# A change to a kernel

A Trainium2 kernel in raw Bass. Each change is traced through the code before it is run; then its result is given, and at the end why.

## The inputs

The reference program's inputs, by name, type and shape:

~~~text
x: float32 [32, 128, 256]
ctx_1024: float32 [32, 128, 256]
g_xattn: float32 [1]
g_ffn: float32 [1]
L0_xattn_Wi: float32 [256, 256]
L0_xattn_bi: float32 [256]
L0_xattn_Wg: float32 [256, 256]
L0_xattn_bg: float32 [256]
L0_xattn_A: float32 [256, 256]
L0_xattn_Bm: float32 [256, 256]
L0_xattn_Wo: float32 [256, 256]
L0_xattn_bo: float32 [256]
L0_xattn_decay: float32 [1, 16, 1]
L0_ffn_w_shared_in: float32 [256, 512]
L0_ffn_w_shared_out: float32 [256, 256]
L0_ffn_w1_shared: float32 [256, 512]
L0_ffn_w2: float32 [8, 256, 256]
L0_ffn_w_gate: float32 [256, 8]
L0_ffn_gate_bias: float32 [8]
~~~

## The kernel

This version passes the check below. Parts that the changes do not touch are left out, as marked.

~~~python
from contextlib import ExitStack
import concourse.bass as bass
from concourse import mybir
F32 = mybir.dt.float32
F32R = mybir.dt.float32r
F16 = mybir.dt.float16
U32 = mybir.dt.uint32
I32 = mybir.dt.int32
ALU = mybir.AluOpType
ACT = mybir.ActivationFunctionType
AX_X = mybir.AxisListType.X
P = 128
B, S, D = 32, 128, 256
KC = D // P
BLOCKS = P // 32
HEADS = 16
E = 8
STEPS = 8
HALVES = 2
J = STEPS // HALVES
TOK = STEPS * B
TILES = S // STEPS
EPS = 1e-5
WARMUP = 6
PSCALE = 256.0
XSCALE = 1024.0
HEADROOM = 32768.0
TINY = 1e-30
WO, SO, SH, W1, WGATE, W2 = range(6)
POW2 = 0x7F800000
ROUND = 8388608.0
CHUNKS = ((0, 4), (4, 4), (8, 4))
DENSE = 12
IDS = 8
def chunk_of(t):
    return next(q for q, (first, n) in enumerate(CHUNKS) if first <= t < first + n)
def last_of(q):
    return CHUNKS[q][0] + CHUNKS[q][1] - 1
def blocks_of(q):
    return 4 * CHUNKS[q][1] + E - 1
def words_of(q):
    return -(-blocks_of(q) // IDS)
def duos_of(q):
    return (blocks_of(q) + 1) // 2
def duos_before(q):
    return sum(duos_of(n) for n in range(q))
MOST_BLOCKS = max(blocks_of(q) for q in range(len(CHUNKS)))
MOST_WORDS = -(-MOST_BLOCKS // IDS)
RING = 4
PIECES = [0, 8, 16, MOST_BLOCKS]
IN_RING = [[sum(1 for n in range(duos_before(q + 1)) if n % RING == r) for r in range(RING)] for q in range(len(CHUNKS))]
def gated_layer(nc, x, ctx_in, g_xattn, g_ffn, Wi, bi, Wg, bg, A, Bm, Wo, bo, decay,
                w_shared_in, w_shared_out, w1_shared, w2, w_gate, gate_bias, out):
    with ExitStack() as stack:
        def sb(name, shape, dt=F32):
            return stack.enter_context(nc.sbuf_tensor(name, shape, dt))
        def two(name, shape, dt=F32):
            return [sb(f"{name}{n}", shape, dt) for n in range(2)]
        def one(name, shape, dt=F32):
            return [sb(name, shape, dt)] * 2
        def sem(name):
            return stack.enter_context(nc.semaphore(name))
# ... lines 63 to 136 left out
        hs_s = (sb("hs_hi", [P, KC, TOK], F16), sb("hs_lo", [P, KC, TOK], F16))
        hid_s = [(sb(f"hid_hi{n}", [P, KC, TOK], F16), sb(f"hid_lo{n}", [P, KC, TOK], F16)) for n in range(2)]
        hid_rows = [sb(f"hid_rows{n}", [P, HALVES, 2, D], F16) for n in range(6)]
        acc = [raw_sq[n] for n in ("Wi", "Wg", "Bm", "A")] + [WgT, BmT, raw_sq["Wo"], raw_sq["so"]] + raw_w2
        hid_t = [raw_wide[n][:, k, :].bitcast(F16).rearrange("p (k r) -> p k r", k=2 * KC) for n in ("sh", "w1") for k in range(KC)]
        y_sb = [squares[n][:, k, :] for n in ("sh", "w1") for k in range(KC)]
        yg = [sb(f"yg{n}", [P, HALVES, 2, D]) for n in range(4)]
        zeros = sb("zeros", [P, 2 * D], F16)
        ones16 = sb("ones16", [P, P], F16)
        upper = sb("upper", [P, P], F16)
        ones8 = sb("ones8", [P, E])
        block_at = sb("block_at", [1, MOST_WORDS * IDS])
        hots = [sb(f"hots{q}", [P, 2 * n, 2, E], F16) for q, (_, n) in enumerate(CHUNKS)]
# ... lines 150 to 154 left out
        near, rounded, needed, upto, before = (sb(n, [P, E]) for n in ("near", "rounded", "needed", "upto", "before"))
# ... lines 156 to 160 left out
        mix = sb("mix", [P, TILES, HALVES, 2])
        hrows = [nc.dram_tensor(f"hrows{n}", [MOST_BLOCKS * P, 2 * D], F16).ap() for n in range(2)]
        yrows = [nc.dram_tensor(f"yrows{n}", [MOST_BLOCKS * P, D], F32).ap() for n in range(2)]
# ... lines 164 to 193 left out
        rec = [stack.enter_context(nc.psum_tensor(f"rec{n}", [P, KC, TOK], F32)) for n in range(2)]
        bank = [stack.enter_context(nc.psum_tensor(f"bank{n}", [P, 512], F32)) for n in range(6)]
# ... lines 196 to 216 left out
        gt_ready, inp_ready, cn_ready = sem("gt_ready"), sem("inp_ready"), sem("cn_ready")
# ... lines 218 to 236 left out
        zeroed = [sem("zeroed0"), sem("zeroed1")]
        prefix_done, routing, routed = sem("prefix_done"), sem("routing"), sem("routed")
        scattered = sem("scattered")
        ht_in = [sem(f"ht_in{r}") for r in range(RING)]
        duo_done, y_ready = sem("duo_done"), sem("y_ready")
        y_out = [sem(f"y_out{r}") for r in range(RING)]
        gathered = [sem(f"gathered{r}") for r in range(4)]
        first_added, combined, mix_ready = sem("first_added"), sem("combined"), sem("mix_ready")
        top_ready, ld_ready, lt_ready = sem("top_ready"), sem("ld_ready"), sem("lt_ready")
        numden, rden_ready, ex_ready, esum_ready, rsum_ready, rsg_ready = (
            sem(n) for n in ("numden_ready", "rden_ready", "ex_ready", "esum_ready", "rsum_ready", "rsg_ready"))
        top_at_ready, chosen_ready, hot_ready, hot_w_ready, picked_ready, wts_ready = (
            sem(n) for n in ("top_at_ready", "chosen_ready", "hot_ready", "hot_w_ready", "picked_ready", "wts_ready"))
# ... lines 250 to 252 left out
        pair_used = [sem(f"pair_used{k}") for k in range(E)]
        BIASES = 16 * 2
        SMALL = 16 * 4
        B_WO, B_SO, B_INP, B_GATE, B_T2, B_LG, B_COUNT = 4, 0, 2, 3, 0, 3, 1
        B_SHA, B_SHB, B_W1A, B_W1B = 0, 1, 0, 1
        B_TX = [1, 1] + [2] * (TILES - 2)
        B_PAIR = [4, 1, 2, 5, 4, 5, 5, 1]
        def flat(t3):
            return t3.rearrange("p a b -> p (a b)")
        def halves(ap):
            return ap.rearrange("p (s b j) -> p s b j", s=HALVES, b=B)
        def by_time(ap):
            return ap.rearrange("p b (j s) -> p s b j", s=HALVES)
        def step_of(t3, t):
            return t3[:, :, :].rearrange("p c (s b j) -> p c s b j", s=HALVES, b=B)[:, :, t % HALVES, :, t // HALVES]
        class Static:
            static = True
            def n(self, m):
                return m + 1
            def steps(self, m, t):
                return STEPS * m + t
            def dma(self, m):
                return 16 * (m // 2 + 1)
            def dense(self, m):
                return DENSE <= m < TILES
            def nth(self, m):
                return m - DENSE + 1
            def pairs(self, m, n):
                return E * (m - DENSE) + n + 1
            def context(self, m):
                return 16 * BLOCKS * (m // 2 + 1)
            def has(self, m):
                return 0 <= m < TILES
            def tile(self, m):
                return m
        LAST = TILES + 3
        def run(eng, iteration):
            for i in range(1, LAST):
                iteration(i, first)
        AT = ([(i, slot) for i in (8, 9, 10, 12) for slot in (0, 2, 3, 5)] + [(13, slot) for slot in (0, 1, 2, 3, 5)]
              + [(14, slot) for slot in (0, 1, 2)] + [(16, slot) for slot in range(6) for _ in range(2)])
        DUOS = {}
        for n, at in enumerate(AT):
            DUOS.setdefault(at, []).append(n)
        START = [AT[duos_before(q)][0] for q in range(len(CHUNKS))]
        COMBINE = {12: (0,), 13: (1, 2), 14: (3,), 16: (4, 5), 17: (6, 7), 18: (8, 9, 10, 11)}
        def duo_bank(n, i, slot):
            if i < TILES:
                return bank[{0: 5, 1: 3, 2: 5, 3: 4, 5: 5}[slot]][:, :]
            return flat(rec[n % 2][:, :, :])
        def duo_chunk(n):
            q = next(q for q in range(len(CHUNKS)) if n < duos_before(q + 1))
            j = n - duos_before(q)
            return q, j, min(2, blocks_of(q) - 2 * j)
        def evacuated(i, slot):
            return max(n for at, ns in DUOS.items() if at <= (i, slot) for n in ns) + 1
        first = Static()
        block = stack.enter_context(nc.Block())
        @block.sync
        def _(sp):
            def part(t2):
                return t2[:, :].rearrange("(b j) e -> b j e", j=J)
            def load_x(m, k):
                sp.dma_start(x_sb[m % 2][:, :], x_tiles[k.tile(m)]).then_inc(x_in[m % 2], 16)
            def load_xr(i, k):
                sp.dma_start(xr_sb[i % 2][:, :], x_tiles[k.tile(i)]).then_inc(xr_in[i % 2], 16)
            def load_c(m, k):
                for i in range(BLOCKS):
                    sp.dma_start(c_sb[m % 2][32 * i:32 * (i + 1), :, :], c_tiles[k.tile(m), i]).then_inc(c_in[m % 2], 16)
            def square(n, w):
                sp.dma_start(raw_sq[n][:, :, :], w.rearrange("(k p) i -> p k i", p=P)).then_inc(load[n], 16)
# ... lines 324 to 352 left out
            def turn_rows(n):
                q, j, blocks = duo_chunk(n)
                if j == 0:
                    sp.wait_ge(scattered, 16 * 4 * (last_of(q) + 1))
                if n < RING:
                    sp.wait_ge(wide_lo, 3)
                else:
                    sp.wait_ge(duo_done, n - RING + 1)
                sp.dma_start_transpose(hid_t[n % RING][:, :, 0:blocks * P],
                                       hrows[q % 2][2 * P * j:2 * P * j + blocks * P, :]).then_inc(ht_in[n % RING], 16)
            def store_y(n):
                q, j, blocks = duo_chunk(n)
                if q >= 2 and j == 0:
                    for r in range(4):
                        sp.wait_ge(gathered[r], 64 * sum(1 for t in range(last_of(q - 2) + 1) if t % 4 == r))
                sp.wait_ge(y_ready, n + 1)
                sp.dma_start(yrows[q % 2][2 * P * j:2 * P * j + blocks * P, :].rearrange("(b p) d -> p b d", p=P),
                             y_sb[n % RING].rearrange("p (b d) -> p b d", d=D)[:, 0:blocks, :]).then_inc(y_out[n % RING], 16)
            def cleared(n, piece):
                if n == 0 and piece == 0:
                    sp.wait_ge(zeros_ready, 1)
                at = slice(PIECES[piece], PIECES[piece + 1])
                sp.dma_start(hrows[n].rearrange("(b p) d -> p b d", p=P)[:, at, :],
                             zeros[:, :].unsqueeze(1).to_broadcast([P, at.stop - at.start, 2 * D])).then_inc(zeroed[n], 16)
            def store_out(t):
                sp.wait_ge(combined, t + 1)
                sp.dma_start(o_tiles[t], acc[t][:, :, :].rearrange("p s d -> p (s d)")).then_inc(out_done[t % 2], 16)
            def iteration(i, k):
                m = i + 3
                if k.has(m):
                    sp.wait_ge(xn1_ready, k.n(m - 2))
                    load_x(m, k)
                m = i + 3
                if k.has(m):
                    sp.wait_ge(turned, k.n(m - 2))
                    load_c(m, k)
                if k.has(i):
                    if k.has(i - 2):
                        sp.wait_ge(x1_ready, k.n(i - 2))
                    load_xr(i, k)
                if i <= 6:
                    cleared((i - 1) // 3, (i - 1) % 3)
                for t in COMBINE.get(i - 1, ()):
                    store_out(t)
                for slot in range(STEPS):
                    for n in DUOS.get((i, slot), ()):
                        store_y(n)
                        if n + RING < duos_before(duo_chunk(n)[0] + 1):
                            turn_rows(n + RING)
                for q in range(len(CHUNKS)):
                    if i == START[q] - 1:
                        for n in range(RING):
                            turn_rows(duos_before(q) + n)
                if k.dense(i - 3):
                    sp.wait_ge(pair_used[E - 1], k.nth(i - 3))
                    sp.dma_start(o_tiles[i - 3], acc[i - 3][:, :, :].rearrange("p s d -> p (s d)")).then_inc(out_done[(i - 3) % 2], 16)
            run(sp, iteration)
            for t in COMBINE[LAST - 1]:
                store_out(t)
            for n in range(2):
                sp.wait_ge(out_done[n], 16 * (TILES // 2))
        @block.tensor
        def _(pe):
            def transposed(dst, src):
                for kr in range(KC):
                    for kc in range(KC):
                        last = pe.transpose(dst[:, kc * D + kr * P:kc * D + (kr + 1) * P],
                                            src[:, kr, kc * P:(kc + 1) * P], ident[:, :])
                return last
            def composed(dst, right):
                for kc in range(KC):
                    for mk in range(KC):
                        last = pe.matmul(dst[:, kc * D:(kc + 1) * D], raw_sq["Wi"][:, mk, kc * P:(kc + 1) * P],
                                         right[:, mk, :], start=(kc == 0 and mk == 0), stop=(mk == KC - 1),
                                         skip_group_check=True)
                return last
            def feature_product(dst, n, acts, start, col=0, done=None):
                w_hi, w_lo = split[n]
                a_hi, a_lo = acts
# ... lines 432 to 441 left out
            def token_product(dst, w, acts, s, start):
                a_hi, a_lo = acts
                first = start
                for kc in range(KC):
                    for a, part in ((a_hi, 0), (a_hi, 1), (a_lo, 0)):
                        last = pe.matmul(dst, a[:, kc, s * P:(s + 1) * P], w(part, kc), start=first,
                                         stop=(kc == KC - 1 and a is a_lo), skip_group_check=True)
                        first = False
                return last
# ... lines 451 to 466 left out
            def pair(n, m):
                q, s = n // 2, n % 2
                last = token_product(bank[B_PAIR[n]][:, :],
                                     lambda part, kc: split["w2"][part][:, kc, 2 * q:2 * q + 2, :].rearrange("p e c -> p (e c)"),
                                     hid_s[m % 2], s, True)
                last.then_inc(pair_done[n], 1)
# ... lines 473 to 532 left out
            def inp_product(a, k):
                if not k.has(a):
                    return
                if a == 1:
                    pe.wait_ge(inp_ready, k.n(0))
                pe.wait_ge(ret_hi, k.n(a))
                pe.wait_ge(ret_lo, k.n(a))
                feature_product(bank[B_INP], "inp", ret_s[a % 2], True).then_inc(inp_done, 1)
            def gate_product(a, k):
                if not k.has(a):
                    return
                if k.has(a - 1):
                    pe.wait_ge(gt_ready, k.n(a - 1))
                if k.has(a - 3):
                    pe.wait_ge(lg_ready, k.n(a - 3))
                if (a - 1, 1) in DUOS:
                    pe.wait_ge(y_ready, evacuated(a - 1, 1))
                feature_product(bank[B_GATE], "gate", ret_s[a % 2], True).then_inc(gate_done, 1)
            def addend_bm(a, k):
                if not k.has(a):
                    return
                pe.wait_ge(bias_in, k.n(a))
                rec_flat = flat(rec[a % 2][:, :, :])
                feature_product(rec_flat, "bm", ret_s[a % 2], False).then_inc(bm_done, 1)
            def addend_a(a, k):
                if not k.has(a):
                    return
                pe.wait_ge(cn_ready, k.n(a))
                for oc in range(KC):
                    for kc in range(KC):
                        last = pe.matmul(rec[a % 2][:, oc, :], whole_a[:, kc, oc * P:(oc + 1) * P], cn[a % 2][:, kc, :],
                                         start=False, stop=(kc == KC - 1), skip_group_check=True)
                last.then_inc(ac_done, 1)
# ... lines 566 to 630 left out
            def w1_part(d, col, dst, done, k):
                if k.dense(d):
                    feature_product(dst, "w1", xn2_s[d % 2], True, col=col).then_inc(done, 1)
                    return
                for s in range(HALVES):
                    last = token_product(dst[:, s * D:(s + 1) * D], lambda part, kc: split["w1"][part][:, kc, col:col + D],
                                         xn2_s[d % 2], s, s == 0)
                last.then_inc(done, 1)
            def duos_at(i, slot):
                for n in DUOS.get((i, slot), ()):
                    if n == 0:
                        pe.wait_ge(w2_lo, E)
                    if i >= TILES:
                        pe.wait_ge(st_ready, STEPS * TILES)
                        if AT[n - 2][0] >= TILES:
                            pe.wait_ge(y_ready, n - 1)
                    elif slot == 0:
                        if (i - 1, 5) in DUOS:
                            pe.wait_ge(y_ready, evacuated(i - 1, 5))
                    elif slot == 1:
                        pe.wait_ge(lg_ready, i - 1)
                    elif slot == 2:
                        pe.wait_ge(y_ready, evacuated(i, 0))
                    elif slot == 3:
                        pe.wait_ge(x1_ready, i)
                    else:
                        pe.wait_ge(y_ready, evacuated(i, 2))
                    duo(n, duo_bank(n, i, slot))
            def iteration(i, k):
# ... lines 660 to 671 left out
                if k.dense(e):
                    pe.wait_ge(pair_used[3], k.nth(e))
                    pair(5, e)
                recurrence(i, 1, k)
# ... lines 676 to 690 left out
                if k.dense(e):
                    pe.wait_ge(pair_used[5], k.nth(e))
                    pair(6, e)
                recurrence(i, 3, k)
# ... lines 695 to 705 left out
                if k.dense(e):
                    if k.has(d):
                        pe.wait_ge(hid_ready, k.n(d))
                    pe.wait_ge(pair_used[1], k.nth(e))
                    pair(7, e)
                recurrence(i, 4, k)
# ... lines 712 to 714 left out
                if k.dense(d):
                    if k.has(c):
                        pe.wait_ge(x1_ready, k.n(c))
                    if k.dense(e):
                        pe.wait_ge(pair_used[4], k.nth(e))
                    pe.wait_ge(hid_hi, k.n(d))
                    pe.wait_ge(hid_lo, k.n(d))
# ... lines 722 to 728 left out
                if k.dense(d):
                    if k.dense(e):
                        pe.wait_ge(pair_used[7], k.nth(e))
                    pair(1, d)
                    pe.wait_ge(inp_ready, min(k.n(a), TILES))
                    if k.dense(e):
                        pe.wait_ge(pair_used[2], k.nth(e))
                    pair(2, d)
                    if (i, 2) in DUOS and i < TILES:
                        pe.wait_ge(y_ready, evacuated(i, 2))
                    if k.dense(e):
                        pe.wait_ge(pair_used[6], k.nth(e))
                    pair(3, d)
                recurrence(i, 6, k)
                x_transposed(f, k)
                addend_a(a, k)
                if k.has(c):
# ... lines 746 to 750 left out
                if k.dense(d):
                    pe.wait_ge(pair_used[0], k.nth(d))
                    pair(4, d)
                recurrence(i, 7, k)
                if k.has(c):
# ... lines 756 to 762 left out
                    if k.dense(d):
                        pe.wait_ge(pair_used[1], k.nth(d))
                    feature_product(bank[B_SHB], "sh", xn2_s[c % 2], True, col=D).then_inc(sh_done, 1)
                    if c == 0:
                        pe.wait_ge(wide_lo, 2)
                    if k.has(a):
                        pe.wait_ge(gt_ready, k.n(a))
                    else:
                        pe.wait_ge(lg_ready, k.n(d))
                    for s in range(HALVES):
                        for kc in range(KC):
                            for v in xn2_s[c % 2]:
                                last = pe.matmul(bank[B_LG][:, s * 2 * E:(s + 1) * 2 * E], v[:, kc, s * P:(s + 1) * P],
                                                 wgate_s[:, kc, :], start=(s == 0 and kc == 0 and v is xn2_s[c % 2][0]),
                                                 stop=(kc == KC - 1 and v is xn2_s[c % 2][1]), skip_group_check=True)
                    last.then_inc(lg_done, 1)
            run(pe, iteration)
        @block.scalar
        def _(act):
            def tanh_step(i, t, k):
                if k.has(i):
                    if t == 0 and k.has(i - 2):
                        act.wait_ge(wo_done, k.n(i - 2))
                    act.wait_ge(sum_done, k.steps(i, t) + 1)
                    act.activation(step_of(state[i % 2], t), step_of(rec[i % 2], t), ACT.Tanh,
                                   scale=1.0 / PSCALE).then_inc(st_ready, 1)
# ... lines 789 to 799 left out
            def bias_set(a, k):
                if not k.has(a):
                    return
                if k.static and a == 0:
                    act.wait_ge(setup_dve, 6)
                if k.static and a == 1:
                    act.wait_ge(setup_dve, 7)
                if k.has(a - 2):
                    act.wait_ge(st_ready, k.steps(a - 2, STEPS))
                act.copy(flat(rec[a % 2][:, :, :]), flat(bm_bias[:, :, :])).then_inc(bias_in, 1)
            def wo_preset(c, k):
# ... lines 811 to 817 left out
                if (c, 3) in DUOS:
                    act.wait_ge(y_ready, evacuated(c, 3))
                if k.dense(c - 2):
                    act.wait_ge(pair_used[4], k.nth(c - 2))
                act.copy(bank[B_WO][:, :].rearrange("p (s d) -> p s d", s=HALVES),
                         bo_fold[:, :].unsqueeze(1).to_broadcast([P, HALVES, D])).then_inc(wo_bias, 1)
            def ret_high(a, k):
                if not k.has(a):
                    return
                act.wait_ge(ret_ready, k.n(a))
                if k.has(a - 1):
                    act.wait_ge(bm_done, k.n(a - 1))
                act.copy(flat(ret_s[a % 2][0][:, :, :]), flat(ret[a % 2][:, :, :])).then_inc(ret_hi, 1)
            def inp_biased(a, k):
                if not k.has(a):
                    return
                act.wait_ge(inp_done, k.n(a))
                if k.has(a - 1):
                    act.wait_ge(cn_ready, k.n(a - 1))
                for kc in range(KC):
                    last = act.activation(inp[a % 2][:, kc, :], bank[B_INP][:, kc * TOK:(kc + 1) * TOK],
                                          ACT.Identity, bias=cols[:, kc:kc + 1])
                last.then_inc(inp_ready, 1)
            def gate_tanh(a, k):
                if not k.has(a):
# ... lines 843 to 870 left out
            def w2_high(e):
                act.wait_ge(load["w2"], 16 * E)
                act.wait_ge(scale_chain, 20)
                act.mul(raw_w2[e][:, :, :], raw_w2[e][:, :, :], scale[:, W2:W2 + 1]).then_inc(scaled, 1)
                act.wait_ge(scaled, e + 4)
                act.copy(split["w2"][0][:, :, e, :], raw_w2[e][:, :, :]).then_inc(ffn2_hi, 1)
# ... lines 877 to 929 left out
            tanh_step(0, 7, first)
            def y_evacuated(i, slot):
                for n in DUOS.get((i, slot), ()):
                    act.wait_ge(duo_done, n + 1)
                    if n < RING:
                        act.wait_ge(wsum_done, 3)
                    else:
                        act.wait_ge(y_out[n % RING], 16 * (n // RING))
                    cols = slice(0, duo_chunk(n)[2] * D)
                    act.copy(y_sb[n % RING][:, cols], duo_bank(n, i, slot)[:, cols]).then_inc(y_ready, 1)
            def y_evacuated_at(i, spot):
                if i < TILES:
                    slots = {2: (0, 1), 3: (2,), 5: (3,), 6: (5,)}.get(spot, ())
                else:
                    slots = (spot - 1,)
                for slot in slots:
                    y_evacuated(i, slot)
            def iteration(i, k):
                a, c, d, f = i + 1, i - 1, i - 2, i + 2
# ... lines 949 to 971 left out
                tanh_step(i, 2, k)
                y_evacuated_at(i, 2)
                bias_set(a, k)
                if i == 1:
                    act.wait_ge(scaled, 3)
                    act.copy(flat(split["w1"][0][:, :, :]), flat(raw_wide["w1"][:, :, :])).then_inc(wide_hi, 1)
                if 3 <= i <= 6:
                    w2_high(2 * (i - 3))
                tanh_step(i, 3, k)
                inp_biased(a, k)
                if k.has(d):
                    act.wait_ge(hid_ready, k.n(d))
                    if k.dense(d):
                        if k.dense(d - 2):
                            act.wait_ge(pair_done[E - 1], k.nth(d - 2))
                        act.copy(flat(hid_s[d % 2][0][:, :, :]), flat(hid[:, :, :])).then_inc(hid_hi, 1)
                    else:
# ... lines 989 to 1014 left out
                tanh_step(i, 7, k)
                if k.has(c):
                    act.wait_ge(sha_done, k.n(c))
                    if k.has(c - 1):
                        act.wait_ge(hs_ready, k.n(c - 1))
                    act.activation(flat(sil_s[:, :, :]), bank[B_SHA][:, :], ACT.Silu, scale=in_un[:, 0:1]).then_inc(sil_s_ready, 1)
                if 3 <= i <= 6:
                    w2_high(2 * (i - 3) + 1)
            run(act, iteration)
        @block.vector
        def _(dve):
            def low(n, whole, hi, signal):
                dve.tensor_tensor(n, whole, hi.bitcast(F32) if hi.dtype == F32R else hi, ALU.subtract).then_inc(signal, 1)
            def weight_max(n, w, names):
                dve.wait_ge(load[n], names)
                dve.tensor_reduce(wmax[:, w:w + 1], {"Wo": raw_sq["Wo"], "so": raw_sq["so"], "sh": raw_wide["sh"], "w1": raw_wide["w1"],
                                                     "wgate": raw_wgate}[n][:, :, :].rearrange("p k d -> p (k d)"),
                                  AX_X, ALU.max, apply_absolute_value=True).then_inc(wmax_ready, 1)
            def expert_max(e):
                dve.wait_ge(load["w2"], 16 * E)
                dve.tensor_reduce(w2max[:, e:e + 1], flat(raw_w2[e][:, :, :]), AX_X, ALU.max,
                                  apply_absolute_value=True).then_inc(wmax_ready, 1)
            def power_scales(lo, hi, n, sums):
                cols = slice(lo, hi)
                dve.tensor_scalar(wsum[:, cols], sums[:, cols], TINY, None, ALU.max).then_inc(scale_chain, 1)
                dve.wait_ge(scale_chain, n + 1)
                dve.reciprocal(wsum[:, cols], wsum[:, cols]).then_inc(scale_chain, 1)
                dve.wait_ge(scale_chain, n + 2)
                dve.tensor_scalar(scale[:, cols].bitcast(I32), wsum[:, cols].bitcast(I32), POW2, None, ALU.bitwise_and).then_inc(scale_chain, 1)
                dve.wait_ge(scale_chain, n + 3)
                dve.tensor_scalar(scale[:, cols], scale[:, cols], HEADROOM, None, ALU.mult).then_inc(scale_chain, 1)
                dve.wait_ge(scale_chain, n + 4)
                dve.reciprocal(unscale[:, cols], scale[:, cols]).then_inc(scale_chain, 1)
# ... lines 1048 to 1065 left out
            def add_pair(n, m, k):
# ... lines 1067 to 1069 left out
                o = acc[m][:, s, :]
                dve.wait_ge(pair_done[n], k.nth(m))
                dve.wait_ge(acc_ready, k.n(m))
                if n >= 2:
                    dve.wait_ge(pair_used[n - 2], k.nth(m))
                dve.scalar_tensor_tensor(out=o, in0=bank[B_PAIR[n]][:, 0:D], scalar=wts[m % 2][:, s, 2 * q:2 * q + 1],
                                         in1=o, op0=ALU.mult, op1=ALU.add).then_inc(pair_half, 1)
                dve.wait_ge(pair_half, k.pairs(m, n))
                dve.scalar_tensor_tensor(out=o, in0=bank[B_PAIR[n]][:, D:2 * D], scalar=wts[m % 2][:, s, 2 * q + 1:2 * q + 2],
                                         in1=o, op0=ALU.mult, op1=ALU.add).then_inc(pair_used[n], 1)
            def combine_first(t):
                dve.wait_ge(gathered[t % 4], 64 * (t // 4 + 1))
                dve.wait_ge(mix_ready, t + 1)
                dve.wait_ge(acc_ready, t + 1)
                for s in range(HALVES):
                    last = dve.scalar_tensor_tensor(out=acc[t][:, s, :], in0=yg[t % 4][:, s, 0, :], scalar=mix[:, t, s, 0:1],
                                                    in1=acc[t][:, s, :], op0=ALU.mult, op1=ALU.add)
                last.then_inc(first_added, 1)
            def combine_second(t):
                dve.wait_ge(first_added, t + 1)
                for s in range(HALVES):
                    last = dve.scalar_tensor_tensor(out=acc[t][:, s, :], in0=yg[t % 4][:, s, 1, :], scalar=mix[:, t, s, 1:2],
                                                    in1=acc[t][:, s, :], op0=ALU.mult, op1=ALU.add)
                last.then_inc(combined, 1)
            def places(q):
                n, base = 2 * CHUNKS[q][1], 7 * q
                pre = bank[B_COUNT]
                dve.wait_ge(prefix_done, q + 1)
                dve.tensor_scalar(near[:, :], pre[:, n * E:(n + 1) * E], 1.0 / P, (P - 1) / (2.0 * P), ALU.mult, ALU.add).then_inc(routing, 1)
                dve.wait_ge(routing, base + 1)
                dve.tensor_scalar(rounded[:, :], near[:, :], ROUND, None, ALU.add).then_inc(routing, 1)
                dve.wait_ge(routing, base + 2)
                dve.tensor_scalar(needed[:, :], rounded[:, :], -ROUND, None, ALU.add).then_inc(routing, 1)
                dve.wait_ge(routing, base + 3)
                dve.tensor_tensor_scan(upto[:, :], ones8[:, :], needed[:, :], 0.0, ALU.mult, ALU.add).then_inc(routing, 1)
                dve.wait_ge(routing, base + 4)
                dve.tensor_tensor(before[:, :], upto[:, :], needed[:, :], ALU.subtract).then_inc(routing, 1)
                blocks = words_of(q) * IDS
                dve.wait_ge(pattern, 1)
                dve.tensor_tensor(reached[:, 0:blocks, :], block_at[:, 0:blocks].unsqueeze(2).to_broadcast([1, blocks, E]),
                                  upto[0:1, :].unsqueeze(1).to_broadcast([1, blocks, E]), ALU.is_ge).then_inc(routing, 1)
                dve.wait_ge(routing, base + 5)
                dve.scalar_tensor_tensor(out=place[:, 0:n, :], in0=before[:, :].unsqueeze(1).to_broadcast([P, n, E]), scalar=float(P),
                                         in1=pre[:, 0:n * E].rearrange("p (g e) -> p g e", g=n),
                                         op0=ALU.mult, op1=ALU.add).then_inc(routing, 1)
# ... lines 1115 to 1136 left out
            def context_turned(a, k):
                if not k.has(a):
                    return
                if k.has(a - 1):
                    dve.wait_ge(c2_ready, k.n(a - 1))
                dve.wait_ge(c_in[a % 2], k.context(a))
                dve.transpose(flat(c_turned[:, :, :]), flat(c_sb[a % 2][:, :, :])).then_inc(turned, 1)
            def scanned(a, k):
                if not k.has(a):
                    return
                dve.wait_ge(c2_ready, k.n(a))
                dve.tensor_tensor_scan(r[a % 2][:, :, :, :].rearrange("p c b t -> p (c b t)"),
                                       dmask[:, :, :, :].rearrange("p c b t -> p (c b t)"),
                                       c2[a % 2][:, :, :, :].rearrange("p c b t -> p (c b t)"),
                                       0.0, ALU.mult, ALU.add).then_inc(r_ready, 1)
# ... lines 1152 to 1162 left out
            def ret_low(a, k):
                if not k.has(a):
                    return
                dve.wait_ge(ret_hi, k.n(a))
                dve.wait_ge(ret_ready, k.n(a))
                if k.has(a - 1):
                    dve.wait_ge(bm_done, k.n(a - 1))
                low(flat(ret_s[a % 2][1][:, :, :]), flat(ret[a % 2][:, :, :]), flat(ret_s[a % 2][0][:, :, :]), ret_lo)
            def blend(a, k):
                if not k.has(a):
                    return
                dve.wait_ge(inp_ready, k.n(a))
                dve.wait_ge(gt_ready, k.n(a))
                if k.has(a - 1):
                    dve.wait_ge(ac_done, k.n(a - 1))
                dve.scalar_tensor_tensor(out=flat(cn[a % 2][:, :, :]), in0=flat(gt[a % 2][:, :, :]), scalar=-1.0,
                                         in1=flat(inp[a % 2][:, :, :]), op0=ALU.add, op1=ALU.mult).then_inc(cn_ready, 1)
            def projected(c, k):
                if not k.has(c):
                    return
                dve.wait_ge(wo_done, k.n(c))
                dve.wait_ge(xr_in[c % 2], k.dma(c))
                dve.scalar_tensor_tensor(out=x1[c % 2][:, :, :].rearrange("p s d -> p (s d)"), in0=bank[B_WO][:, :],
                                         scalar=unscale[:, WO:WO + 1], in1=xr_sb[c % 2][:, :],
                                         op0=ALU.mult, op1=ALU.add).then_inc(x1_ready, 1)
            def x_stats(f, k):
                if not k.has(f):
                    return
                dve.wait_ge(x_in[f % 2], k.dma(f))
                for s in range(HALVES):
                    last = dve.bn_stats(st1[f % 2][:, s, :], x_sb[f % 2][:, s * D:(s + 1) * D])
                last.then_inc(ln1_stats, 1)
            def x_aggregate(f, k):
                if not k.has(f):
                    return
                for s in range(HALVES):
                    last = dve.bn_aggr(mv1[f % 2][:, s, :], st1[f % 2][:, s, :])
                last.then_inc(ln1_aggr, 1)
            def x_variance(f, k):
                if not k.has(f):
                    return
                dve.wait_ge(ln1_aggr, k.n(f))
                dve.tensor_scalar(ve1[f % 2][:, :], mv1[f % 2][:, :, 1], EPS, None, ALU.add)
                dve.tensor_scalar(nm1[f % 2][:, :], mv1[f % 2][:, :, 0], -1.0, None, ALU.mult).then_inc(ln1_var, 1)
            def first_moments(f):
                x_stats(f, first)
                dve.wait_ge(ln1_stats, first.n(f))
                x_aggregate(f, first)
                x_variance(f, first)
# ... lines 1212 to 1294 left out
            def expert_scales():
                dve.wait_ge(wsum_done, 4)
                power_scales(W2, W2 + 1, 16, bank[5])
                dve.wait_ge(scale_chain, 21)
                dve.tensor_tensor(out_un[:, 1:2], unhidden[:, 1:2], unscale[:, W2:W2 + 1], ALU.mult).then_inc(scale_chain, 1)
                dve.wait_ge(scale_chain, 22)
                dve.tensor_tensor(tgf_un[:, :], out_un[:, 1:2], tgf, ALU.mult).then_inc(scale_chain, 1)
                dve.wait_ge(scale_chain, 23)
            def odds(d, k):
                if not k.has(d):
                    return
                dve.wait_ge(numden, k.n(d))
                dve.reciprocal(rden[:, :, :], den[:, :, :]).then_inc(rden_ready, 1)
                dve.wait_ge(rden_ready, k.n(d))
                dve.tensor_tensor(ex[:, :, :], num[:, :, :], rden[:, :, :], ALU.mult).then_inc(ex_ready, 1)
                dve.wait_ge(ex_ready, k.n(d))
                dve.tensor_reduce(esum[:, :], ex[:, :, :], AX_X, ALU.add).then_inc(esum_ready, 1)
# ... lines 1312 to 1500 left out
        def _(pool):
# ... lines 1502 to 1506 left out
            def low(n, whole, hi, signal):
                pool.tensor_tensor(n, whole, hi, ALU.subtract).then_inc(signal, 1)
            def x_rstd(f, k):
                if not k.has(f):
                    return
                pool.wait_ge(ln1_var, k.n(f))
                pool.tensor_tensor(rs1[f % 2][:, :], ve1[f % 2][:, :], minus_half[:, :], ALU.pow).then_inc(ln1_rstd, 1)
                pool.wait_ge(ln1_rstd, k.n(f))
                pool.tensor_tensor(nr1[f % 2][:, :], nm1[f % 2][:, :], rs1[f % 2][:, :], ALU.mult).then_inc(ln1_shift, 1)
            def w2_low(e):
                pool.wait_ge(ffn2_hi, e + 2)
                low(split["w2"][1][:, :, e, :], raw_w2[e][:, :, :], split["w2"][0][:, :, e, :], w2_lo)
# ... lines 1519 to 1544 left out
            low(flat(split["w1"][1][:, :, :]), flat(raw_wide["w1"][:, :, :]), flat(split["w1"][0][:, :, :]), wide_lo)
            def scatter(t, s, pick):
                q = chunk_of(t)
                if t == CHUNKS[q][0] and s == 0 and pick == 0:
                    pool.wait_ge(zeroed[q % 2], 16 * (len(PIECES) - 1))
                    pool.wait_ge(routed, 7 * q + 5)
                    if q >= 2:
                        for r in range(RING):
                            pool.wait_ge(ht_in[r], 16 * IN_RING[q - 2][r])
                at = (2 * (t - CHUNKS[q][0]) + s) * 2 + pick
                pool.indirect_dma_start(hrows[q % 2], bass.IndirectOffsetOnAxis(ap=slots_i[q][:, at:at + 1], axis=0),
                                        hid_rows[t % 6][:, s, :, :].rearrange("p a d -> p (a d)"), None,
                                        bounds_check=blocks_of(q) * P - 1, oob_is_err=False).then_inc(scattered, 16)
            def gather(t, s, pick):
                q = chunk_of(t)
                if t == CHUNKS[q][0] and s == 0 and pick == 0:
                    for r in range(RING):
                        pool.wait_ge(y_out[r], 16 * IN_RING[q][r])
                if t >= 4 and s == 0 and pick == 0:
                    pool.wait_ge(combined, t - 3)
                at = (2 * (t - CHUNKS[q][0]) + s) * 2 + pick
                pool.indirect_dma_start(yg[t % 4][:, s, pick, :], None, yrows[q % 2],
                                        bass.IndirectOffsetOnAxis(ap=slots_i[q][:, at:at + 1], axis=0),
                                        bounds_check=blocks_of(q) * P - 1, oob_is_err=False).then_inc(gathered[t % 4], 16)
            SCATTERS, GATHERS = {}, {}
            def spread(plan, tiles, spots):
                rows = [(t, s, pick) for t in tiles for s in range(HALVES) for pick in range(2)]
                for row, at in zip(rows, spots, strict=True):
                    plan.setdefault(at, []).append(row)
            def slots(*iterations, each=1):
                return [(i, t) for i in iterations for t in range(STEPS) for _ in range(each)]
            spread(SCATTERS, range(0, 4), slots(6, 7))
            spread(SCATTERS, range(4, 8), slots(10, 11))
            spread(GATHERS, range(0, 4), slots(12, 13))
            spread(SCATTERS, range(8, 12), slots(14, 15))
            spread(GATHERS, range(4, 8), slots(16, each=2))
            spread(GATHERS, range(8, 12), slots(17, each=2))
            def moves(i, t):
                if i < TILES and ((i, t) in SCATTERS or (i, t) in GATHERS):
                    pool.wait_ge(st_ready, STEPS * i + t + 1)
                for row in SCATTERS.get((i, t), ()):
                    scatter(*row)
                for row in GATHERS.get((i, t), ()):
                    gather(*row)
            def iteration(i, k):
                c, d, f = i - 1, i - 2, i + 2
                moves(i, 0)
                moves(i, 1)
                if k.has(d) and d < TILES - 1:
                    pool.wait_ge(hs_hi, k.n(d))
                    if k.has(d - 1):
                        pool.wait_ge(so_done, k.n(d - 1))
                    low(flat(hs_s[1][:, :, :]), flat(hs[:, :, :]), flat(hs_s[0][:, :, :]), hs_lo)
                moves(i, 2)
                x_rstd(f, k)
                moves(i, 3)
                if k.has(c):
                    pool.wait_ge(ln2_var, k.n(c))
                    pool.tensor_tensor(rs2[c % 2][:, :], ve2[c % 2][:, :], minus_half[:, :], ALU.pow).then_inc(ln2_rstd, 1)
                    pool.wait_ge(ln2_rstd, k.n(c))
                    pool.tensor_tensor(nr2[c % 2][:, :], nm2[c % 2][:, :], rs2[c % 2][:, :], ALU.mult).then_inc(ln2_shift, 1)
                if k.has(d) and d < TILES - 1:
                    pool.wait_ge(hid_hi, k.n(d))
                    if k.dense(d):
                        if k.dense(d - 2):
                            pool.wait_ge(pair_done[E - 1], k.nth(d - 2))
                        low(flat(hid_s[d % 2][1][:, :, :]), flat(hid[:, :, :]), flat(hid_s[d % 2][0][:, :, :]), hid_lo)
                    else:
                        low(hid_rows[d % 6][:, :, 1, :], hid[:, :, :], hid_rows[d % 6][:, :, 0, :], hid_lo)
                moves(i, 4)
                if 3 <= i <= 6:
                    w2_low(2 * (i - 3))
                    w2_low(2 * (i - 3) + 1)
                for t in range(5, STEPS):
                    moves(i, t)
            run(pool, iteration)
_INS = ["x", "ctx_1024", "g_xattn", "g_ffn", "L0_xattn_Wi", "L0_xattn_bi", "L0_xattn_Wg", "L0_xattn_bg", "L0_xattn_A",
        "L0_xattn_Bm", "L0_xattn_Wo", "L0_xattn_bo", "L0_xattn_decay", "L0_ffn_w_shared_in", "L0_ffn_w_shared_out",
        "L0_ffn_w1_shared", "L0_ffn_w2", "L0_ffn_w_gate", "L0_ffn_gate_bias"]
_OUTS = [((B, S, D), "float32")]
def kernel(**inputs):
# ... lines 1626 to 1631 left out
    for name in _INS:
        a = _np.ascontiguousarray(inputs[name])
        arrays[f"in_{name}_dram"] = a
        args.append(nc.dram_tensor(f"in_{name}_dram", a.shape, _mybir.dt.from_np(a.dtype), kind="ExternalInput").ap())
    for i, (shape, dtype) in enumerate(_OUTS):
        dt = _mybir.dt.from_np(_np.dtype(dtype))
        args.append(nc.dram_tensor(f"out_{i}_dram", shape, dt, kind="ExternalOutput").ap())
# ... lines 1639 to 1642 left out
~~~

## The check

Each version is built for the chip and then run in the instruction-level simulator with its race detector on. The run must end, and the outputs must be finite and agree with the reference within bounds. A version can fail by a data race, a semaphore race, a deadlock, NaN or inf, wrong values, a read of memory that it has not written, or a refusal by the build. The simulator fills memory that was never written with NaN and refuses most reads of bytes that still belong to an earlier tile.

## Change 1, to the kernel above

~~~diff
--- before.py
+++ after.py
@@ -29,8 +29,9 @@
 WO, SO, SH, W1, WGATE, W2 = range(6)
 POW2 = 0x7F800000
 ROUND = 8388608.0
-CHUNKS = ((0, 4), (4, 4), (8, 4))
-DENSE = 12
+CHUNKS = ((0, 3), (3, 4), (7, 4))
+DENSE = 11
+FETCHED = 6
 IDS = 8
 def chunk_of(t):
     return next(q for q, (first, n) in enumerate(CHUNKS) if first <= t < first + n)
@@ -140,7 +141,7 @@
         acc = [raw_sq[n] for n in ("Wi", "Wg", "Bm", "A")] + [WgT, BmT, raw_sq["Wo"], raw_sq["so"]] + raw_w2
         hid_t = [raw_wide[n][:, k, :].bitcast(F16).rearrange("p (k r) -> p k r", k=2 * KC) for n in ("sh", "w1") for k in range(KC)]
         y_sb = [squares[n][:, k, :] for n in ("sh", "w1") for k in range(KC)]
-        yg = [sb(f"yg{n}", [P, HALVES, 2, D]) for n in range(4)]
+        yg = [sb(f"yg{n}", [P, HALVES, 2, D]) for n in range(FETCHED)]
         zeros = sb("zeros", [P, 2 * D], F16)
         ones16 = sb("ones16", [P, P], F16)
         upper = sb("upper", [P, P], F16)
@@ -240,7 +241,7 @@
         ht_in = [sem(f"ht_in{r}") for r in range(RING)]
         duo_done, y_ready = sem("duo_done"), sem("y_ready")
         y_out = [sem(f"y_out{r}") for r in range(RING)]
-        gathered = [sem(f"gathered{r}") for r in range(4)]
+        gathered = [sem(f"gathered{r}") for r in range(FETCHED)]
         first_added, combined, mix_ready = sem("first_added"), sem("combined"), sem("mix_ready")
         top_ready, ld_ready, lt_ready = sem("top_ready"), sem("ld_ready"), sem("lt_ready")
         numden, rden_ready, ex_ready, esum_ready, rsum_ready, rsg_ready = (
@@ -289,15 +290,18 @@
         def run(eng, iteration):
             for i in range(1, LAST):
                 iteration(i, first)
-        AT = ([(i, slot) for i in (8, 9, 10, 12) for slot in (0, 2, 3, 5)] + [(13, slot) for slot in (0, 1, 2, 3, 5)]
-              + [(14, slot) for slot in (0, 1, 2)] + [(16, slot) for slot in range(6) for _ in range(2)])
+        AT = ([(i, slot) for i in (7, 8) for slot in (0, 1, 2, 3, 5)] + [(11, slot) for slot in (2, 3, 5)]
+              + [(12, slot) for slot in (0, 1, 2, 3, 5)] + [(13, slot) for slot in (0, 1, 2)] + [(14, 1)]
+              + [(15, slot) for slot in (1, 2, 4)] + [(16, slot) for slot in range(5) for _ in range(2)][:9])
         DUOS = {}
         for n, at in enumerate(AT):
             DUOS.setdefault(at, []).append(n)
         START = [AT[duos_before(q)][0] for q in range(len(CHUNKS))]
-        COMBINE = {12: (0,), 13: (1, 2), 14: (3,), 16: (4, 5), 17: (6, 7), 18: (8, 9, 10, 11)}
+        COMBINE = {11: (0,), 12: (1, 2), 16: (3, 4), 17: (5, 6), 18: (7, 8, 9, 10)}
         def duo_bank(n, i, slot):
             if i < TILES:
+                if i == TILES - 1:
+                    return bank[{1: 3, 2: 2, 4: 3}[slot]][:, :]
                 return bank[{0: 5, 1: 3, 2: 5, 3: 4, 5: 5}[slot]][:, :]
             return flat(rec[n % 2][:, :, :])
         def duo_chunk(n):
@@ -363,8 +367,8 @@
             def store_y(n):
                 q, j, blocks = duo_chunk(n)
                 if q >= 2 and j == 0:
-                    for r in range(4):
-                        sp.wait_ge(gathered[r], 64 * sum(1 for t in range(last_of(q - 2) + 1) if t % 4 == r))
+                    for r in range(FETCHED):
+                        sp.wait_ge(gathered[r], 64 * sum(1 for t in range(last_of(q - 2) + 1) if t % FETCHED == r))
                 sp.wait_ge(y_ready, n + 1)
                 sp.dma_start(yrows[q % 2][2 * P * j:2 * P * j + blocks * P, :].rearrange("(b p) d -> p b d", p=P),
                              y_sb[n % RING].rearrange("p (b d) -> p b d", d=D)[:, 0:blocks, :]).then_inc(y_out[n % RING], 16)
@@ -649,8 +653,16 @@
                             pe.wait_ge(y_ready, evacuated(i - 1, 5))
                     elif slot == 1:
                         pe.wait_ge(lg_ready, i - 1)
+                    elif i == TILES - 1 and slot == 2:
+                        pe.wait_ge(inp_ready, TILES)
+                        pe.wait_ge(pair_used[2], first.nth(i - 3))
+                    elif i == TILES - 1 and slot == 4:
+                        pe.wait_ge(y_ready, evacuated(i, 1))
+                    elif slot == 2 and (i, 0) in DUOS:
+                        pe.wait_ge(y_ready, evacuated(i, 0))
                     elif slot == 2:
-                        pe.wait_ge(y_ready, evacuated(i, 0))
+                        if (i - 1, 5) in DUOS:
+                            pe.wait_ge(y_ready, evacuated(i - 1, 5))
                     elif slot == 3:
                         pe.wait_ge(x1_ready, i)
                     else:
@@ -733,9 +745,9 @@
                     pe.wait_ge(inp_ready, min(k.n(a), TILES))
                     if k.dense(e):
                         pe.wait_ge(pair_used[2], k.nth(e))
-                    pair(2, d)
                     if (i, 2) in DUOS and i < TILES:
                         pe.wait_ge(y_ready, evacuated(i, 2))
+                    pair(2, d)
                     if k.dense(e):
                         pe.wait_ge(pair_used[6], k.nth(e))
                     pair(3, d)
@@ -769,6 +781,7 @@
                         pe.wait_ge(gt_ready, k.n(a))
                     else:
                         pe.wait_ge(lg_ready, k.n(d))
+                        pe.wait_ge(y_ready, evacuated(TILES - 1, 4))
                     for s in range(HALVES):
                         for kc in range(KC):
                             for v in xn2_s[c % 2]:
@@ -939,7 +952,7 @@
                     act.copy(y_sb[n % RING][:, cols], duo_bank(n, i, slot)[:, cols]).then_inc(y_ready, 1)
             def y_evacuated_at(i, spot):
                 if i < TILES:
-                    slots = {2: (0, 1), 3: (2,), 5: (3,), 6: (5,)}.get(spot, ())
+                    slots = {2: (0, 1), 3: (2,), 5: (3, 4), 6: (5,)}.get(spot, ())
                 else:
                     slots = (spot - 1,)
                 for slot in slots:
@@ -975,8 +988,8 @@
                 if i == 1:
                     act.wait_ge(scaled, 3)
                     act.copy(flat(split["w1"][0][:, :, :]), flat(raw_wide["w1"][:, :, :])).then_inc(wide_hi, 1)
-                if 3 <= i <= 6:
-                    w2_high(2 * (i - 3))
+                if 2 <= i <= 5:
+                    w2_high(2 * (i - 2))
                 tanh_step(i, 3, k)
                 inp_biased(a, k)
                 if k.has(d):
@@ -1018,8 +1031,8 @@
                     if k.has(c - 1):
                         act.wait_ge(hs_ready, k.n(c - 1))
                     act.activation(flat(sil_s[:, :, :]), bank[B_SHA][:, :], ACT.Silu, scale=in_un[:, 0:1]).then_inc(sil_s_ready, 1)
-                if 3 <= i <= 6:
-                    w2_high(2 * (i - 3) + 1)
+                if 2 <= i <= 5:
+                    w2_high(2 * (i - 2) + 1)
             run(act, iteration)
         @block.vector
         def _(dve):
@@ -1078,17 +1091,17 @@
                 dve.scalar_tensor_tensor(out=o, in0=bank[B_PAIR[n]][:, D:2 * D], scalar=wts[m % 2][:, s, 2 * q + 1:2 * q + 2],
                                          in1=o, op0=ALU.mult, op1=ALU.add).then_inc(pair_used[n], 1)
             def combine_first(t):
-                dve.wait_ge(gathered[t % 4], 64 * (t // 4 + 1))
+                dve.wait_ge(gathered[t % FETCHED], 64 * (t // FETCHED + 1))
                 dve.wait_ge(mix_ready, t + 1)
                 dve.wait_ge(acc_ready, t + 1)
                 for s in range(HALVES):
-                    last = dve.scalar_tensor_tensor(out=acc[t][:, s, :], in0=yg[t % 4][:, s, 0, :], scalar=mix[:, t, s, 0:1],
+                    last = dve.scalar_tensor_tensor(out=acc[t][:, s, :], in0=yg[t % FETCHED][:, s, 0, :], scalar=mix[:, t, s, 0:1],
                                                     in1=acc[t][:, s, :], op0=ALU.mult, op1=ALU.add)
                 last.then_inc(first_added, 1)
             def combine_second(t):
                 dve.wait_ge(first_added, t + 1)
                 for s in range(HALVES):
-                    last = dve.scalar_tensor_tensor(out=acc[t][:, s, :], in0=yg[t % 4][:, s, 1, :], scalar=mix[:, t, s, 1:2],
+                    last = dve.scalar_tensor_tensor(out=acc[t][:, s, :], in0=yg[t % FETCHED][:, s, 1, :], scalar=mix[:, t, s, 1:2],
                                                     in1=acc[t][:, s, :], op0=ALU.mult, op1=ALU.add)
                 last.then_inc(combined, 1)
             def places(q):
@@ -1560,12 +1573,12 @@
                 if t == CHUNKS[q][0] and s == 0 and pick == 0:
                     for r in range(RING):
                         pool.wait_ge(y_out[r], 16 * IN_RING[q][r])
-                if t >= 4 and s == 0 and pick == 0:
-                    pool.wait_ge(combined, t - 3)
+                if t >= FETCHED and s == 0 and pick == 0:
+                    pool.wait_ge(combined, t - FETCHED + 1)
                 at = (2 * (t - CHUNKS[q][0]) + s) * 2 + pick
-                pool.indirect_dma_start(yg[t % 4][:, s, pick, :], None, yrows[q % 2],
+                pool.indirect_dma_start(yg[t % FETCHED][:, s, pick, :], None, yrows[q % 2],
                                         bass.IndirectOffsetOnAxis(ap=slots_i[q][:, at:at + 1], axis=0),
-                                        bounds_check=blocks_of(q) * P - 1, oob_is_err=False).then_inc(gathered[t % 4], 16)
+                                        bounds_check=blocks_of(q) * P - 1, oob_is_err=False).then_inc(gathered[t % FETCHED], 16)
             SCATTERS, GATHERS = {}, {}
             def spread(plan, tiles, spots):
                 rows = [(t, s, pick) for t in tiles for s in range(HALVES) for pick in range(2)]
@@ -1573,18 +1586,24 @@
                     plan.setdefault(at, []).append(row)
             def slots(*iterations, each=1):
                 return [(i, t) for i in iterations for t in range(STEPS) for _ in range(each)]
-            spread(SCATTERS, range(0, 4), slots(6, 7))
-            spread(SCATTERS, range(4, 8), slots(10, 11))
-            spread(GATHERS, range(0, 4), slots(12, 13))
-            spread(SCATTERS, range(8, 12), slots(14, 15))
-            spread(GATHERS, range(4, 8), slots(16, each=2))
-            spread(GATHERS, range(8, 12), slots(17, each=2))
+            spread(SCATTERS, range(0, 3), slots(5, 6)[:12])
+            spread(SCATTERS, range(3, 7), slots(9, 10))
+            spread(GATHERS, range(0, 3), slots(11, 12)[:12])
+            spread(SCATTERS, range(7, 11), slots(13, 14))
+            spread(GATHERS, range(3, 5), slots(15))
+            spread(GATHERS, range(5, 7), slots(16))
+            spread(GATHERS, range(7, 11), slots(17, each=2))
+            def two_ago(t, s, pick):
+                n = 4 * t + 2 * s + pick - 2
+                pool.wait_ge(gathered[n // 4 % FETCHED], 64 * (n // 4 // FETCHED) + 16 * (n % 4 + 1))
             def moves(i, t):
                 if i < TILES and ((i, t) in SCATTERS or (i, t) in GATHERS):
                     pool.wait_ge(st_ready, STEPS * i + t + 1)
                 for row in SCATTERS.get((i, t), ()):
                     scatter(*row)
                 for row in GATHERS.get((i, t), ()):
+                    if i >= TILES:
+                        two_ago(*row)
                     gather(*row)
             def iteration(i, k):
                 c, d, f = i - 1, i - 2, i + 2
@@ -1612,9 +1631,9 @@
                     else:
                         low(hid_rows[d % 6][:, :, 1, :], hid[:, :, :], hid_rows[d % 6][:, :, 0, :], hid_lo)
                 moves(i, 4)
-                if 3 <= i <= 6:
-                    w2_low(2 * (i - 3))
-                    w2_low(2 * (i - 3) + 1)
+                if 2 <= i <= 5:
+                    w2_low(2 * (i - 2))
+                    w2_low(2 * (i - 2) + 1)
                 for t in range(5, STEPS):
                     moves(i, t)
             run(pool, iteration)
~~~

### Trace

1. Hunks in order.
- Constants: CHUNKS becomes (0,3),(3,4),(7,4), DENSE 11, FETCHED 6.
- `yg`: six buffers. `gathered`: six semaphores.
- AT, COMBINE and `duo_bank`: new duo times, with banks 3, 2, 3 at i=15.
- `store_y`: waits on six `gathered` semaphores.
- `duos_at`: new waits for (15,2), (15,4), and for slot 2 without slot 0.
- PE: `pair(2, d)` moves below the `y_ready` wait. The logits on bank 3 gain a `y_ready` wait.
- ACT: slot 4 is evacuated at spot 5. `w2_high` moves to i=2..5.
- DVE: combine indices modulo 6.
- Pool: gather indices and the reuse wait, the spread plans, the new `two_ago`, and `w2_low` at i=2..5.

2. Counts. `blocks_of` gives 19, 23, 23, and `duos_of` gives 10, 12, 12, so 34 duos. AT holds 10+3+5+3+1+3+9 = 34. The duo boundaries are 10 and 22, AT[10]=(11,2) and AT[22]=(15,1), so START=[7,11,15]. MOST_BLOCKS stays 23 and PIECES stays monotonic. The strict zips hold: 12 rows against `[:12]`, 16 against two iterations, 8 against `slots(15)`, 8 against `slots(16)`, 16 against `each=2`.

3. Space. `yg` grows by two buffers of 2*2*256*4 = 4096 bytes each, 8 KiB per partition, while `hots` shrinks slightly. The full total cannot be formed because allocations are left out.

4. Ring of transposed rows. At the end of i=6, `turn_rows(0..3)` wait for `scattered` 16*4*3=192. The scatters at (5,0)..(6,3) are exactly 12. Could chunk 1's scatters supply that count? They start at (9,0) behind `st_ready` 73, after the duos of iterations 7 and 8, which consume rows turned only after the 192 wait. Chunk 1 needs 448 from 28 scatters, issued by (10,7); chunk 2 needs 704 from 44, issued by (14,7). `turn_rows(10)` waits `duo_done` 7 and writes ring 2, whose last user is duo 6. Closed by `sp.wait_ge(duo_done, n - RING + 1)`.

5. Clearing. `hrows0` is cleared at i=1..3 and `hrows1` at 4..6. The scatters at (5,0) and (9,0) wait for `zeroed` 48. Chunk 2 reuses `hrows0` after `ht_in` reaches 48, 48, 32, 32 (IN_RING[0] = 3,3,2,2). Duo 10's transpose is next on ring 2 and comes after duo 6, so the counts are not borrowed.

6. Banks at i=15. Duo 22 takes bank 3 after `lg_ready` 14, the logits of tile 13, which themselves came after `gt_ready` 16. Duo 23 takes bank 2 after `inp_ready` 16 and `pair_used[2]` nth(12)=2. `pair(2, 13)` then shares bank 2; it now stands below `pe.wait_ge(y_ready, evacuated(i, 2))`, which is 24. Duo 24 takes bank 3 after `y_ready` 23, and the logits of tile 14 wait for 25. There is no `gate_product` at i=15, as a=16. No printed PSUM conflict appears here.

7. Can the moved pair lock? ACT evacuates duo 23 at spot 3 and duo 24 at spot 5, in `duo_done` order. PE stands after recurrence 5 when it waits for 24, so it has issued duo 23. The same wait was already there before `pair(3)`; only pair 2 moved below it. The place of `add_pair(2)` on DVE is left out, but nothing printed closes a cycle.

8. At i=14 the only duo is (14,1), on bank 3 after `lg_ready` 13; `gate_product(15)` waits `y_ready` 22 = evacuated(14,1). At (11,2), (11,0) is absent and (10,5) is absent, so no `y_ready` wait is made on bank 5. Its previous duo, n=9 at (8,5), was evacuated in iteration 8, and later recurrence steps order PE after ACT. Dense pairs start at i=13 with duos 0, 1, 2 there, the old pattern of i=14 shifted by one.

9. w2 moved one iteration earlier. `w2_high(0)` at i=2 waits `load["w2"]` 128 and `scale_chain` 20. Would DVE reach `expert_scales` in time? Its call site is left out, so this cannot be decided. `scaled` reaches 3 by i=1 and e+4 after each own increment. `w2_low` waits `ffn2_hi` e+2, and duo 0 at (7,0) waits `w2_lo` 8, which is complete after i=5. The wait that frees `hid_rows` is also left out.

10. Gathers, buffers. Tiles 0..2 are gathered at (11,0)..(12,3) and combined at 11 and 12. Tiles 3, 4 go at 15 and combine at 16, tiles 5, 6 at 16 and 17, tiles 7..10 at 17 and 18. Reuse: t=6 waits `combined` 1, t=10 waits 5. `combine_first(6)` waits `gathered[0]` 128, a full total, and tile 6's gathers start only after tile 0 was consumed. The `y_out` waits for chunk 1 are 96, 96, 80, 80, and duo 22's store on ring 2 follows ACT's wait for `y_out[2]` 80. `store_y(22)` waits 64 on three semaphores and 0 on the rest, harmless.

11. `two_ago`. For the row numbered 4t+2s+pick, n is two less, and Pool waits `gathered[n // 4 % FETCHED]` for `64 * (n // 4 // FETCHED) + 16 * (n % 4 + 1)`. First trip at (16,0), row (5,0,0): number 20, n=18, tile 4, n%4=2, value 48 on `gathered[4]`. Which gathers of tile 4 are issued? All four: 16, 17, 18 and 19, the last at (15,7). No earlier wait on Pool shows number 19 ordered after 18. Each adds 16, so gathers 16, 17 and 19 can meet 48 with 18 unfinished.

12. Middle trip, row (5,1,0): number 22, n=20, value 16 on `gathered[5]`. Numbers 20 and 21 are both issued, on the same semaphore. Number 21's 16, or part of each, meets the wait. Last trip, row (10,1,1): number 43, n=41, tile 10, value 32 on `gathered[4]` after base 64, so 64+32=96. The gathers 40, 41, 42 are issued, and 40 with 42 can make 96. Only n%4=3 gives a full total without a companion on that semaphore.

13. Does queue order save it? All are indirect DMAs from Pool. The Trainium skill, in "DMA: Bandwidth & Descriptors", says that two DMAs in flight on one semaphore let the wait for the first pass before it has fully landed, and that one semaphore per in-flight slot is needed. Nothing reads `yg` on the strength of this wait, since `combine_first` uses full totals, so data stays right. The ambiguity lies in the semaphore alone. The other printed DMA waits avoid it: `x_in[m % 2]`, `y_out[r]` and `ht_in[r]` per slot, `scattered` at chunk totals.

14. Weighing. Banks, rings and buffer reuse close as far as the printed lines show. The remaining fault is `two_ago`, whose partial counts can be met by a different gather's increments on three trips in four from i=16. It should be reported as a semaphore race unless the detector takes one Pool queue as completing in order. A hang from the earlier w2 work is possible but rests on unseen lines. The forecast is a semaphore race at the first partial `gathered` wait.

Verdict before the run: it fails with a semaphore race (chance of passing: 36 in 100).

### Result

The version failed with a semaphore race.

~~~text
SemaphoreRace: Pool (I-11006) waits for semaphore $211 gathered4 >= 48, which can be met by Pool (I-10991) (incremented it to 16), Pool (I-10995) (incremented it to 32), Pool (I-10999) (incremented it to 48) and also by Pool (I-10995) (incremented it to 32), Pool (I-10999) (incremented it to 48), Pool (I-11003) (incremented it to 64): on hardware the wait may pass after either.
~~~

## Trying a fix

Steps 11 and 12 found it: at (16,0) `two_ago(5, 0, 0)` asks `gathered4 >= 48` for gather 18, while I-10991, I-10995, I-10999 and I-11003 are tile 4's gathers, 16 to 19, so I-11003 can stand in. A repair needs each pick on its own semaphore, keeping two gathers in flight.

~~~diff
--- before.py
+++ after.py
@@ -243,4 +243,6 @@
         y_out = [sem(f"y_out{r}") for r in range(RING)]
         gathered = [sem(f"gathered{r}") for r in range(FETCHED)]
+        def landed(t, pick):
+            return gathered[2 * (t % 3) + pick], 32 * (t // 3 + 1)
         first_added, combined, mix_ready = sem("first_added"), sem("combined"), sem("mix_ready")
         top_ready, ld_ready, lt_ready = sem("top_ready"), sem("ld_ready"), sem("lt_ready")
@@ -368,6 +370,7 @@
                 q, j, blocks = duo_chunk(n)
                 if q >= 2 and j == 0:
-                    for r in range(FETCHED):
-                        sp.wait_ge(gathered[r], 64 * sum(1 for t in range(last_of(q - 2) + 1) if t % FETCHED == r))
+                    for t in range(last_of(q - 2) + 1):
+                        for pick in range(2):
+                            sp.wait_ge(*landed(t, pick))
                 sp.wait_ge(y_ready, n + 1)
                 sp.dma_start(yrows[q % 2][2 * P * j:2 * P * j + blocks * P, :].rearrange("(b p) d -> p b d", p=P),
@@ -1092,5 +1095,6 @@
                                          in1=o, op0=ALU.mult, op1=ALU.add).then_inc(pair_used[n], 1)
             def combine_first(t):
-                dve.wait_ge(gathered[t % FETCHED], 64 * (t // FETCHED + 1))
+                for pick in range(2):
+                    dve.wait_ge(*landed(t, pick))
                 dve.wait_ge(mix_ready, t + 1)
                 dve.wait_ge(acc_ready, t + 1)
@@ -1576,8 +1580,10 @@
                 if t >= FETCHED and s == 0 and pick == 0:
                     pool.wait_ge(combined, t - FETCHED + 1)
+                if t >= 3 and s == 0:
+                    pool.wait_ge(*landed(t - 3, pick))
                 at = (2 * (t - CHUNKS[q][0]) + s) * 2 + pick
                 pool.indirect_dma_start(yg[t % FETCHED][:, s, pick, :], None, yrows[q % 2],
                                         bass.IndirectOffsetOnAxis(ap=slots_i[q][:, at:at + 1], axis=0),
-                                        bounds_check=blocks_of(q) * P - 1, oob_is_err=False).then_inc(gathered[t % FETCHED], 16)
+                                        bounds_check=blocks_of(q) * P - 1, oob_is_err=False).then_inc(landed(t, pick)[0], 16)
             SCATTERS, GATHERS = {}, {}
             def spread(plan, tiles, spots):
@@ -1596,5 +1602,6 @@
             def two_ago(t, s, pick):
                 n = 4 * t + 2 * s + pick - 2
-                pool.wait_ge(gathered[n // 4 % FETCHED], 64 * (n // 4 // FETCHED) + 16 * (n % 4 + 1))
+                done, total = landed(n // 4, pick)
+                pool.wait_ge(done, total - 16 * (1 - n % 4 // 2))
             def moves(i, t):
                 if i < TILES and ((i, t) in SCATTERS or (i, t) in GATHERS):
~~~

Two gathers back has the same pick, so each `two_ago` count now covers every increment issued on its semaphore. Tiles three apart share one, and the wait on tile t - 3 orders the later increments after the counted ones, which keeps the waits on DVE and SP sound. The number of semaphores stays six. The remaining risk is a fault hidden so far, likely in the earlier w2 work or the left-out DVE schedule. Chance of passing: 77 in 100.

The patched version passed the check.

The pass confirms that no count is ambiguous in the simulator; the patched version was not run on a chip. It cures the race and keeps the two-back pacing. It adds Pool waits on tile t - 3, from i=15 on, because tiles three apart share a semaphore. "A repair needs each pick on its own semaphore" is too strong: semaphores taken by row number modulo three would also separate these gathers. The w2 risk was a guess at left-out lines.

## Why change 1 failed

The rule is that each DMA increment which a wait does not count, and which no earlier wait already shows landed, must be ordered after the wait, or after the increments that it counts; gather 19 is ordered after neither at the wait for 48. The Trainium skill's "DMA: Bandwidth & Descriptors" agrees: DMAs in flight on one semaphore can fill each other's count. Before the change, `gathered` was awaited only at full multiples of 64. On a chip the wait may also pass early, but `combine_first` uses full totals, so the data stays right and only pacing suffers.

The trace in hindsight. Step 11 decided it. Its example leaves gather 18 unfinished while the message's second set leaves 16; both follow from the same count. Steps 12 and 13 hold on recount.

Steps 7 and 9 leaned partly on left-out lines. The patched version keeps the moved `pair(2, d)`, the bank choices and the earlier `w2_high`, so the hang feared in steps 9 and 14 does not occur in the simulator. The hedge in step 14, that one Pool queue might count as completing in order, is settled against: a DMA's packets may be spread over engines, and nothing is ordered across them.

To carry over. When a change adds or alters a wait on a DMA semaphore, list every DMA on that semaphore that may be issued before the wait passes. Unless an earlier wait already shows it landed, each must be counted by the value or be issued only after the counted ones have landed, as the patch's wait on tile t - 3 ensures for the waits on DVE and SP.
